# A change to a kernel

A Trainium2 kernel in raw Bass. Each change is traced through the code before it is run; then its result is given, and at the end why.

## The inputs

From the reference program:

~~~python
kernel_name = 'mk_conv_attn_hybrid_d2_conv_nhwc768_r4_fec9df'
~~~

The reference program's inputs, by name, type and shape:

~~~text
x: float32 [4, 16, 16, 192]
L0_conv_gate_w: float32 [8, 192]
L0_conv_fc1_w: float32 [8, 512, 192]
L0_conv_fc1_b: float32 [8, 512]
L0_conv_fc2_w: float32 [8, 192, 512]
L0_conv_fc2_b: float32 [8, 192]
L0_conv_w1_w: float32 [512, 192]
L0_conv_w1_b: float32 [512]
L0_conv_w3_w: float32 [512, 192]
L0_conv_w3_b: float32 [512]
L0_conv_w2_w: float32 [192, 512]
L0_conv_w2_b: float32 [192]
L1_attn_w_qkv: float32 [576, 192]
L1_attn_w_out: float32 [192, 192]
L1_attn_b_out: float32 [192]
L1_ffn_w_gate: float32 [192, 16]
L1_ffn_expert_bias: float32 [16]
L1_ffn_wg: float32 [16, 192, 384]
L1_ffn_wu: float32 [16, 192, 384]
L1_ffn_wd: float32 [16, 384, 192]
L1_ffn_swg: float32 [192, 384]
L1_ffn_swu: float32 [192, 384]
L1_ffn_swd: float32 [384, 192]
~~~

## The kernel

This version passes the check below. Parts that the changes do not touch are left out, as marked.

~~~python
from contextlib import ExitStack
import numpy as np
import concourse.bass as bass
from concourse import mybir
ALU = mybir.AluOpType
ACT = mybir.ActivationFunctionType
AXX = mybir.AxisListType.X
F32 = mybir.dt.float32
F32R = mybir.dt.float32r
I32 = mybir.dt.int32
U32 = mybir.dt.uint32
P = 128
IMAGES, TOKENS_IMG = 4, 256
T = IMAGES * TOKENS_IMG
NT = T // P
C = 192
CH = 96
NCH = C // CH
GROUP = C // 32
HEADS, D = 12, 16
HG = 32
HPC = P // HG
HC = HEADS // HPC
QKC = 2 * HC
HALF = T // 2
TOPK = 2
# ... lines 27 to 30 left out
EMPTY_ROW = 8192
C_IDENT = 0
C_GAVG = C_IDENT + P
C_TRI = C_GAVG + CH
C_IOTA = C_TRI + P
C_MASK = C_IOTA + P
C_TOK1 = C_MASK + TOKENS_IMG
C_BLK = C_TOK1 + TOPK * NT
C_SUBT = C_BLK + NB1 + 1
C_SUM = C_SUBT + NT * E1
C_LOW = C_SUM + P
C_ALL = C_LOW + 1
def constants():
# ... lines 44 to 55 left out
    c[:E1, C_SUBT:C_SUBT + NT * E1] = np.tile(e[:, None] < e[None, :], (1, NT))
# ... lines 57 to 61 left out
        self.l, self.E, self.NB, self.I, self.IC, self.hid = n, experts, blocks, inner, inner // P, hid
# ... lines 63 to 99 left out
def build(nc, d, out):
    with ExitStack() as ctx:
        def sb(name, shape, dt=F32):
            return ctx.enter_context(nc.sbuf_tensor(name, shape, dt))
        def sem(name):
            return ctx.enter_context(nc.semaphore(name))
        bank = ctx.enter_context(nc.psum_tensor("bank", [P, 8, 512], F32))
        xn_rows = [nc.dram_tensor(f"xn_rows{l}", [T, C], F32).ap() for l in range(2)]
        y_rows = [nc.dram_tensor(f"y_rows{l}", [TOPK * T, C], F32).ap() for l in range(2)]
        def by_tile(ap):
            return ap.rearrange("(j p) c -> p j c", p=P)
# ... lines 111 to 115 left out
        mask = const[:, C_MASK:C_MASK + TOKENS_IMG]
# ... lines 117 to 120 left out
        ones = sb("ones", [P, P])
        with nc.sbuf_tensor("w_first", [P, E1 * NCH * 2 * I1], F32) as w_first:
# ... lines 123 to 159 left out
        def w_parts(k, c, m):
            o = NCH * QKC * P + k * C if c is None else (k * QKC + c) * P
            return w_high[:, o:o + m], w_low[:, o:o + m]
# ... lines 163 to 165 left out
        EARLY = a // per_expert
        MIDDLE = (a + 3 * HC * T) // per_expert
        fc2_b = w_second[:, E0 * (I0 // P) * C:(E0 * (I0 // P) + E0) * C]
        w2_b = w_second[:, (E0 * (I0 // P) + E0) * C:(E0 * (I0 // P) + E0 + 1) * C]
        with nc.sbuf_tensor("scratch", [P, 4096], F32) as scratch:
            pass
        with nc.sbuf_tensor("xn_high", [P, NCH, T], F32R) as xn_high:
            with nc.sbuf_tensor("xn_low", [P, NCH, T], F32R) as xn_low:
# ... lines 174 to 177 left out
        TABLES = TOPK * NT * (P + 2 * (NB1 + 1))
        sb("behind_tables", [P, 4096 - TABLES])
        def scratch_at(o, *dims):
            n = int(np.prod(dims))
            ap = scratch[:, o:o + n]
            return ap.rearrange("p (a b) -> p a b", a=dims[0]) if len(dims) == 2 else ap.rearrange(
                "p (a b c) -> p a b c", a=dims[0], b=dims[1])
# ... lines 185 to 213 left out
        SCAN_PAD = NT // 2
        scan = sb("scan", [P, 3, SCAN_PAD + NT, E1])
        before = sb("before", [P, NT + 1, E1])
# ... lines 217 to 238 left out
        def y_back_at(ap, tiles):
            return ap.rearrange("p (k j c) -> p k j c", k=TOPK, j=tiles)
# ... lines 241 to 246 left out
        exp_first = sb("exp_first", [P, 1])
        exp_sum = sb("exp_sum", [P, 4, 4])
        exp_inv = sb("exp_inv", [P, 2, 4])
        o_inv = act_h[:, 0:TOKENS_IMG]
        q_high = [act_h, hid_t]
        e1 = [w_first[:, o:o + 4 * TOKENS_IMG].rearrange("p (a b) -> p a b", a=4)
              for o in (0, 4 * TOKENS_IMG)] + [scratch_at(2048, 4, TOKENS_IMG)]
        LATE = -(-2 * 4 * TOKENS_IMG // per_expert)
# ... lines 255 to 266 left out
        x_tok_in, s_fc2b, x_biased = sem("x_tok_loaded"), sem("fc2_bias_loaded"), sem("x_biased")
        act_c, dve_c, pool_c = sem("act_own"), sem("dve_own"), sem("pool_own")
        chan_ready, dev_ready = sem("chan_stats_ready"), sem("chan_dev_ready")
        gmean_ps, gvar_ps = sem("group_mean_in_psum"), sem("group_var_in_psum")
        var_ready, std_ready = sem("var_ready"), sem("std_ready")
        xn_t_ready = sem("xn_t_ready")
        tp_ps = sem("norm_transposed_in_psum")
        tp_out = sem("norm_transposes_copied")
        xn_stored = sem("xn_rows_stored")
        xn_tok_ready = sem("xn_tok_ready")
        layers = []
        for l, (E, NB, I) in enumerate(((E0, NB0, I0), (E1, NB1, I1))):
            layers.append(Layer(l, E, NB, I, (hid0, hid1)[l], sem))
        L0, L1 = layers
        qk_ps, v_ps, v_out = sem("qk_in_psum"), sem("v_in_psum"), sem("v_copied")
        high_ready, parts_ready = sem("qk_high_part_ready"), sem("qk_parts_ready")
        sc_ps, nmax_ready, e1_ready, att_ready = (
            sem("scores_in_psum"), sem("neg_max_ready"), sem("exp_ready"), sem("att_ready"))
        att_t_ps, p2_ready, av_ps = sem("att_t_in_psum"), sem("p2_ready"), sem("av_in_psum")
        o_raw_ready, spread_ps = sem("o_raw_ready"), sem("sums_in_psum")
        o_ready, proj_ps, x_new = sem("o_ready"), sem("proj_in_psum"), sem("x_updated")
        out_done = sem("out_stored")
        def chained(eng, s):
            n = [0]
            def step(ins):
                n[0] += 1
                ins.then_inc(s, 1)
            def join():
                eng.wait_ge(s, n[0])
            def go(ins):
                step(ins)
                join()
            return step, join, go
        N_HEADS = IMAGES * HEADS
        N_PAIRS = N_HEADS // 2
        N_CHUNKS = N_HEADS // HPC
        PAIRS_CHUNK = HPC // 2
        VALUES, SPREAD, PROJECT = 1, 2, 3
        def chunk_at(p, lag):
            c = (p - lag + 1) // PAIRS_CHUNK - 1
            return None if (p - lag + 1) % PAIRS_CHUNK or c < 0 or c >= N_CHUNKS else c
        def image_at(p):
            c = chunk_at(p, PROJECT)
            return c // HC if c is not None and c % HC == HC - 1 else None
        STEPS = range(N_PAIRS + PROJECT)
        PASSES = ((0, 0), (1, 0), (0, 1))
        plan = {
            0: (["logits", (0, 0), (0, 1), "rows", (1, 0), "count", (1, 1), "rank", (2, 0), "expert", (2, 1), (3, 0),
                 (3, 1), "slots", (4, 0), (4, 1), (5, 0), (5, 1), (6, 0), (6, 1), "first rows", (7, 0), (7, 1)],
                ["best0", "best1", "top2", 0, "pads", 1, "ended", "expert", "blocks", "places", 2, "slots", 3, "weights", 4, "diag0", 5,
                 "diag1", 6, 7]),
            1: ([(0, 1), (1, 0), "count", (1, 1), "rank", (2, 0), (2, 1), "expert", (3, 0), "slots", (3, 1), (4, 0),
                 (4, 1), (5, 0), (5, 1), "first rows", "out0", "out1"],
                ["best0", "best1", "top2", "pads", 0, "ended", "blocks", "places", "expert", 1, "slots", 2, 3,
                 "weights", 4, 5]),
        }
        SUM_BANKS = ((0, 3, 4, 5, 6, 7, 3, 4), (2, 3, 4, 0, 5, 6, 7, 1))
        OWN = ((2, 3), (1, 3, 5))
        SUM_ORDER = ((2, 3, 0, 1, 4, 5, 6, 7), (1, 3, 5, 0, 2, 4, 6, 7))
        def sum_no(L, j):
            return SUM_ORDER[L.l].index(j) + 1
        def sum_at(L, j):
            return bank[:, SUM_BANKS[L.l][j], 0:C]
        SECOND_HALF = 3
        def bc(ap, axis, shape):
            return ap.unsqueeze(axis).to_broadcast(shape)
        block = ctx.enter_context(nc.Block())
        def bring_back(eng, L, k):
            for i in range(2):
                eng.wait_ge(L.scattered[i], 16 * ((L.NB + 1 - i) // 2))
            parts = len(y_back[L.l])
            for q in range(parts):
                eng.dma_start(y_back[L.l][q][:, k], by_tile(y_rows[L.l])
                              [:, k * NT + q * NT // parts:k * NT + (q + 1) * NT // parts]).then_inc(L.y_in[q], 16)
        @block.sync
        def _(sp):
# ... lines 343 to 371 left out
            sp.dma_start(w_second[:], d["down"]).then_inc(s_w1b, 16)
            sp.wait_ge(sc_ps, N_PAIRS)
            for e in range(EARLY, MIDDLE):
                sp.dma_start(wg_up[:, e], d["gate_up"][:, e]).then_inc(s_w1a, 16)
            sp.wait_ge(att_t_ps, N_PAIRS - 1)
            for e in range(LATE):
                sp.dma_start(wg_up[:, e], d["gate_up"][:, e]).then_inc(s_w1a, 16)
            sp.wait_ge(proj_ps, IMAGES)
            for e in range(MIDDLE, E1):
                sp.dma_start(wg_up[:, e], d["gate_up"][:, e]).then_inc(s_w1a, 16)
            bring_back(sp, L1, 0)
            for q in range(4):
                t = slice(q * NT // 4, (q + 1) * NT // 4)
                sp.wait_ge(L1.sum_ready, len(OWN[1]) + q + 1 if q < 3 else NT)
                sp.wait_ge(L1.own_sums, TOPK * min(q + 1, len(OWN[1])))
                sp.dma_start(by_tile(out)[:, t], x_tok[:, t]).then_inc(out_done, 16)
            sp.wait_ge(out_done, 16 * 4)
        def pool_blocks(pool, L):
            pool.wait_ge(L.slots_ready, 1)
            pool.wait_ge(xn_stored, 16 * (L.l + 1))
            def gather(b):
                pool.indirect_dma_start(
                    rows[b % 2][:], None, xn_rows[L.l],
                    bass.IndirectOffsetOnAxis(slot_tok[:, b:b + 1].bitcast(U32), 0),
                    bounds_check=T - 1, oob_is_err=False).then_inc(L.rows_in[b % 2], 16)
            def scatter(b):
                pool.wait_ge(L.y_ready, b + 1)
                pool.indirect_dma_start(
                    y_rows[L.l], bass.IndirectOffsetOnAxis(slot_row[:, b:b + 1].bitcast(U32), 0), y[b % 2][:], None,
                    bounds_check=TOPK * T - 1, oob_is_err=False).then_inc(L.scattered[b % 2], 16)
            AHEAD = 4
            for b in range(AHEAD):
                if b >= 2:
                    pool.wait_ge(L.rows_t_ps, b - 1)
                gather(b)
            for b in range(L.NB):
                scatter(b)
                if b + AHEAD <= L.NB:
                    pool.wait_ge(L.rows_t_ps, b + AHEAD - 1)
                    gather(b + AHEAD)
        @block.gpsimd
        def _(pool):
            fills = [(ones[:], 1.0), (rows[0][:], 0.0), (rows[1][:], 0.0),
                     (xn_t[CH:CH + 1, 1, :], 1.0), (rows_t[CH:CH + 1, 1, :], 1.0),
                     (v_tok[:, :, :, D:HG], 0.0), (v_tok[:, :, :, D:D + 1], 1.0),
                     (before[:, 0, :], 0.0), (scan[:], 0.0)]
            for n, (ap, v) in enumerate(fills):
                nc.gpsimd.memset(ap, v).then_inc(pool_c, 1)
                pool.wait_ge(pool_c, n + 1)
            pool.sem_inc(filled, 1)
            pool.wait_ge(x_tok_in, 32)
            nc.gpsimd.tensor_tensor(x_tok[:], x_tok[:], bc(w2_b, 1, [P, NT, C]), ALU.add).then_inc(x_biased, 1)
            pool_blocks(pool, L0)
            pool_blocks(pool, L1)
        def tp_bank(which, n):
            return 6 + n % 2 if which == 0 else (1, 2, 6, 7)[n] if which == 1 else (1, 2, 0, 7)[n]
        def act_norm_transposes(act, which, pairs):
            for n in pairs:
                act.wait_ge(tp_ps, which * (NT // 2) + n + 1)
                src = bank[:, tp_bank(which, n), :]
                if which == 0:
                    ins = nc.scalar.copy(xn_tok[:, 2 * n:2 * n + 2, :],
                                         src[:, 0:2 * C].rearrange("p (j c) -> p j c", c=C))
                else:
                    ins = nc.scalar.copy((xn_high if which == 1 else xn_t)[0:CH, :, 2 * n * P:(2 * n + 2) * P],
                                         src[0:CH].rearrange("p (k t) -> p k t", k=NCH))
                ins.then_inc(tp_out, 1)
        def act_std(act, which, half):
            act.wait_ge(var_ready, 2 * which + half)
            tiles = tok_rstd[:, half * NT // 2:(half + 1) * NT // 2]
            nc.scalar.sqrt(tiles, tiles).then_inc(std_ready, 1)
        def act_shared(act, L, s):
            ic = s % L.IC
            act.wait_ge(L.sh_a_ps, s + 1)
            if s >= 2:
                act.wait_ge(L.sh_h_ready, s - 1)
            if L.l == 0:
                ins = nc.scalar.activation(g_sh[s % 2][:], bank[:, 4 + s % 2, :], ACT.Gelu,
                                           bias=b13[:, 0, ic:ic + 1])
            else:
                ins = nc.scalar.activation(g_sh[s % 2][:], bank[:, 4 + s % 2, :], ACT.Silu)
            ins.then_inc(L.sh_g_ready, 1)
        def act_rows(act, L, b):
            act.wait_ge(L.rows_t_ps, b + 1)
            nc.scalar.copy(rows_t[0:CH], bank[0:CH, 0, 0:NCH * P].rearrange("p (k t) -> p k t", k=NCH)
                           ).then_inc(L.rows_t_ready, 1)
        def act_block(act, L, b):
            act.wait_ge(L.first_ps, b + 1)
            if L.l == 0:
                nc.scalar.activation(act_h[:], bank[:, 5, :], ACT.Gelu).then_inc(L.hid_ready, 1)
            else:
                if not isinstance(b, int) or b > 0:
                    act.wait_ge(L.hid_ready, b)
                nc.scalar.activation(act_g[:], bank[:, 5, 0:I1], ACT.Silu).then_inc(L.gate_act, 1)
# ... lines 466 to 479 left out
        def _(act):
# ... lines 481 to 496 left out
            for n in range(2 * QKC):
# ... lines 498 to 501 left out
                if c < HC:
                    if n >= 2:
                        act.wait_ge(parts_ready, n - 1)
                    ins = nc.scalar.copy(q_high[n % 2][:].bitcast(F32R), bank[:, n % 6, :])
                else:
                    ins = nc.scalar.mul(k_high[:, c - HC, half * HALF:(half + 1) * HALF], bank[:, n % 6, :],
                                        D ** -0.5)
                ins.then_inc(high_ready, 1)
            def exp_scores(p):
                act.wait_ge(nmax_ready, p + 1)
                if p >= 3:
                    act.wait_ge(att_t_ps, p - 2)
                for q in range(4):
                    ins = nc.scalar.activation(e1[p % 3][:, q, :], bank[:, 2 * (p % 2) + q // 2, (q % 2) * 256:(q % 2 + 1) * 256],
                                               ACT.Exp, bias=neg_max[:, p % 4, q:q + 1],
                                               accum_out=exp_sum[:, p % 4, q:q + 1])
                ins.then_inc(e1_ready, 1)
            def exp_att(p):
                act.wait_ge(att_t_ps, p + 1)
                if p >= 3:
                    act.wait_ge(av_ps, (p - 3) // PAIRS_CHUNK + 1)
                nc.scalar.activation(p2_t[p % 3].rearrange("p a b -> p (a b)"),
                                     bank[:, 4:6, :].rearrange("p a b -> p (a b)"), ACT.Exp).then_inc(p2_ready, 1)
            def out_copy(c):
                act.wait_ge(av_ps, c + 1)
                if c >= 2:
                    act.wait_ge(o_ready, c - 1)
                nc.scalar.copy(o_raw[:, c % 2, :], bank[:, 6, 0:TOKENS_IMG]).then_inc(o_raw_ready, 1)
            def value_copy(n):
                act.wait_ge(v_ps, n + 1)
                nc.scalar.copy(v_tok[:, 2 * n:2 * n + 2, :, 0:D].rearrange("p j h d -> p (j h) d"),
                               bank[:, 6 + n % 2, 0:2 * C].rearrange("p (m d) -> p m d", d=D)).then_inc(v_out, 1)
            act.wait_ge(filled, 1)
            nc.scalar.activation(exp_first[:], ones[:, 0:1], ACT.Exp)
            value_copy(0)
            exp_scores(0)
            value_copy(1)
            exp_scores(1)
            value_copy(2)
            value_copy(3)
            for p in STEPS:
                if p + 2 < N_PAIRS:
                    exp_scores(p + 2)
                if p == N_PAIRS:
                    act_std(act, 2, 0)
                if chunk_at(p, VALUES) is not None:
                    out_copy(chunk_at(p, VALUES))
                if p < N_PAIRS:
                    exp_att(p)
            act_norm_transposes(act, 2, (0, 1))
            act_std(act, 2, 1)
            act_norm_transposes(act, 2, (2, 3))
            act.wait_ge(xn_tok_ready, 2 * NT)
            act.dma_start(by_tile(xn_rows[1]), xn_tok[:]).then_inc(xn_stored, 16)
            for s in range(2 * L1.IC):
                act_shared(act, L1, s)
                if s == 1:
                    act.wait_ge(L1.gap_ready, 1)
                    nc.scalar.activation(gap_e[:], gap[:], ACT.Exp).then_inc(L1.gap_exp, 1)
            act_blocks(act, L1)
            bring_back(act, L1, 1)
        @block.vector
        def _(dve):
            v = nc.vector
            step, join, go = chained(dve, dve_c)
            for k in range(NCH):
                dve.wait_ge(s_x[k], 16)
# ... lines 569 to 574 left out
            dve.wait_ge(gmean_ps, 1)
            go(v.tensor_copy(grp_mean[:], bank[0:CH, 0, 0:NCH * IMAGES]))
            go(v.tensor_tensor(chan_dev[:], chan_mv[:, :, 0], grp_mean[:], ALU.subtract))
            go(v.tensor_tensor(chan_dev[:], chan_dev[:], chan_dev[:], ALU.mult))
            v.tensor_tensor(chan_dev[:], chan_dev[:], chan_mv[:, :, 1], ALU.add).then_inc(dev_ready, 1)
            dve.wait_ge(gvar_ps, 1)
            v.tensor_scalar(grp_rstd[:], bank[0:CH, 0, 64:64 + NCH * IMAGES], 1e-5, None, ALU.add
                            ).then_inc(var_ready, 1)
            dve.wait_ge(std_ready, 1)
            go(v.reciprocal(grp_rstd[:], grp_rstd[:]))
            for img in range(IMAGES):
                for k in range(NCH):
                    n = k * IMAGES + img
                    span = slice(img * TOKENS_IMG, (img + 1) * TOKENS_IMG)
                    v.tensor_scalar(xn_t[0:CH, k, span], x_t[:, k, span], grp_mean[:, n:n + 1],
                                    grp_rstd[:, n:n + 1], ALU.subtract, ALU.mult).then_inc(xn_t_ready, 1)
            def route(L, stage):
                E, NBP = L.E, L.NB + 1
# ... lines 593 to 605 left out
                elif stage == "top2":
                    v.tensor_tensor(gap[:], top8[:, :, 1], top8[:, :, 0], ALU.subtract).then_inc(L.gap_ready, 1)
                    join()
                    go(v.tensor_copy(choice[:], top8i[:, :, 0:TOPK]))
                    dve.wait_ge(s_tables, 16)
                    iota_e = bc(iota[:, 0:E], 1, [P, NT, E])
                    for k in range(TOPK):
                        step(v.tensor_tensor(picked[:, k, :, 0:E], iota_e,
                                             bc(choice[:, :, k], 2, [P, NT, E]), ALU.is_equal))
                    join()
                    dve.wait_ge(filled, 1)
                    go(v.tensor_tensor(scan[:, 0, SCAN_PAD:, 0:E], picked[:, 0, :, 0:E], picked[:, 1, :, 0:E], ALU.add))
                    for n, back in enumerate((1, 2, 4)):
                        dst = scan[:, n + 1, SCAN_PAD:, 0:E] if n < 2 else before[:, 1:, 0:E]
                        ins = v.tensor_tensor(dst, scan[:, n, SCAN_PAD:, 0:E],
                                              scan[:, n, SCAN_PAD - back:SCAN_PAD - back + NT, 0:E], ALU.add)
                        if n < 2:
                            go(ins)
                    ins.then_inc(L.before_ready, 1)
                elif stage == "weights":
# ... lines 626 to 657 left out
                elif stage == "expert":
                    dve.wait_ge(L.expert_ps, 1)
                    for g, size in enumerate(L.sizes):
                        v.tensor_scalar(blk_weights[:, g, 0:NBP], bank[0:1, 3, 264:264 + NBP], float(E - 1),
                                        float(size), ALU.min, ALU.mult).then_inc(L.expert_ready, 1)
                elif stage == "blocks":
                    n = TOPK * NT
# ... lines 665 to 675 left out
                elif stage == "slots":
# ... lines 677 to 680 left out
                    v.tensor_scalar(slot_tok[:, 0:NBP], slot_row[:, 0:NBP], EMPTY_ROW | (T - 1), None,
                                    ALU.bitwise_and).then_inc(L.slots_ready, 1)
            def shared(L, s):
                half, ic = s // L.IC, s % L.IC
                dve.wait_ge(L.sh_c_ps, s + 1)
                dve.wait_ge(L.sh_g_ready, s + 1)
                if L.l and half:
                    dve.wait_ge(xn_stored, 32)
                    dve.wait_ge(tp_ps, NT // 2 * 3)
                dst = L.hid[half][ic]
                if L.l == 0:
                    ins = v.scalar_tensor_tensor(dst, bank[:, 1 + s % 2, :], b13[:, 1, ic:ic + 1],
                                                 g_sh[s % 2][:], ALU.add, ALU.mult)
                else:
                    ins = v.tensor_tensor(dst, bank[:, 1 + s % 2, :], g_sh[s % 2][:], ALU.mult)
                ins.then_inc(L.sh_h_ready, 1)
            def add_tile(L, j):
                dve.wait_ge(L.sum_ps, sum_no(L, j))
                if L.l == 0 and sum_no(L, j) == 1:
                    dve.wait_ge(x_biased, 1)
                v.tensor_tensor(x_tok[:, j, :], x_tok[:, j, :], sum_at(L, j), ALU.add).then_inc(L.sum_ready, 1)
# ... lines 702 to 714 left out
            def w_low_parts():
                dve.wait_ge(w_high_ready, 1)
                for q in range(4):
                    q = slice(q * qkv_size // 4, (q + 1) * qkv_size // 4)
                    v.tensor_tensor(w_low[:, q], wqkv[:, q], w_high[:, q].bitcast(F32), ALU.subtract
                                    ).then_inc(w_low_ready, 1)
            def hid_copy(L, b):
                dve.wait_ge(L.hid_t_ps, b + 1)
                v.tensor_copy(hid_t[:, 0:L.I], bank[:, 7, 0:L.I]).then_inc(L.hid_t_ready, 1)
            def product(L, b):
                dve.wait_ge(L.up_ps, b + 1)
                dve.wait_ge(L.gate_act, b + 1)
                v.tensor_tensor(act_h[:, 0:I1], bank[:, 6, 0:I1], act_g[:], ALU.mult).then_inc(L.hid_ready, 1)
            def result(L, b, u, turn):
                if L.l == 0:
                    at = dve.value_load(blk_weights[0:1, 2, bass.ds(b, 1)], min_val=0, max_val=(E0 - 1) * C)
                dve.wait_ge(L.y_ps, b + 1)
                if not isinstance(turn, int) or turn > 0:
                    dve.wait_ge(L.scattered[u], turn * 16)
                if L.l:
                    ins = v.tensor_copy(y[u][:], bank[:, 1, 0:C])
                else:
                    ins = v.tensor_tensor(y[u][:], bank[:, 1, 0:C], fc2_b[:, bass.ds(at, C)], ALU.add)
                ins.then_inc(L.y_ready, 1)
# ... lines 739 to 767 left out
            def ln_stats(half):
                tiles = range(half * NT // 2, (half + 1) * NT // 2)
                for j in tiles:
                    step(v.bn_stats(tok_stats[:, j, :], x_tok[:, j, :]))
                join()
                for j in tiles:
                    step(v.bn_aggr(tok_mv[:, j, :], tok_stats[:, j, :]))
                join()
                t = slice(tiles[0], tiles[-1] + 1)
                v.tensor_scalar(tok_rstd[:, t], tok_mv[:, t, 1], 1e-5, None, ALU.add).then_inc(var_ready, 1)
            def ln_rows(which, half):
                tiles = range(half * NT // 2, (half + 1) * NT // 2)
                t = slice(tiles[0], tiles[-1] + 1)
                dve.wait_ge(std_ready, 2 * which + half)
                go(v.reciprocal(tok_rstd[:, t], tok_rstd[:, t]))
                for j in tiles:
                    v.tensor_scalar(xn_tok[:, j, :], x_tok[:, j, :], tok_mv[:, j, 0:1], tok_rstd[:, j:j + 1],
                                    ALU.subtract, ALU.mult).then_inc(xn_tok_ready, 1)
            def stage(L, s):
                if isinstance(s, int):
                    shared(L, s)
                else:
                    route(L, s)
            for s in plan[0][1]:
# ... lines 792 to 802 left out
            def xn_low_parts(pairs):
                for n in pairs:
                    dve.wait_ge(tp_out, NT // 2 + n + 1)
                    t = slice(2 * n * P, (2 * n + 2) * P)
                    v.tensor_tensor(xn_low[0:CH, :, t], bank[0:CH, tp_bank(1, n), :].rearrange("p (k t) -> p k t", k=NCH),
                                    xn_high[0:CH, :, t].bitcast(F32), ALU.subtract).then_inc(xn_low_ready, 1)
# ... lines 809 to 815 left out
            for n in range(2 * QKC):
# ... lines 817 to 819 left out
                span = slice(half * HALF, (half + 1) * HALF)
                dve.wait_ge(high_ready, n + 1)
                if c < HC:
                    ins = v.scalar_tensor_tensor(q_parts[:, c, span], q_high[n % 2][:], minus_low,
                                                 bank[:, n % 6, :], ALU.mult, ALU.add)
                else:
                    ins = v.scalar_tensor_tensor(k_low[:, c - HC, span], bank[:, n % 6, :], D ** -0.5,
                                                 k_high[:, c - HC, span].bitcast(F32), ALU.mult, ALU.subtract)
                ins.then_inc(parts_ready, 1)
            def neg_maximum(p):
                dve.wait_ge(sc_ps, p + 1)
                b = 2 * (p % 2)
                v.tensor_reduce(neg_max[:, p % 4, :], bank[:, b:b + 2, :].rearrange("p b (a k) -> p (b a) k", a=2),
                                AXX, ALU.max, negate=True).then_inc(nmax_ready, 1)
            neg_maximum(0)
            neg_maximum(1)
            def attention(p):
                dve.wait_ge(e1_ready, p + 1)
                go(v.reciprocal(exp_inv[:, p % 2, :], exp_sum[:, p % 4, :]))
                for q in range(4):
                    ins = v.scalar_tensor_tensor(e1[p % 3][:, q, :], e1[p % 3][:, q, :], exp_inv[:, p % 2, q:q + 1],
                                                 mask, ALU.mult, ALU.mult)
                    if q < 3:
                        step(ins)
                ins.then_inc(att_ready, 1)
            def out_norm(c):
                dve.wait_ge(spread_ps, c + 1)
                if c >= HC:
                    dve.wait_ge(proj_ps, c // HC)
                go(v.reciprocal(o_inv, bank[:, 7, 0:TOKENS_IMG]))
                v.tensor_tensor(o_t[:, c % HC, :], o_raw[:, c % 2, :], o_inv, ALU.mult
                                ).then_inc(o_ready, 1)
            def residual(img):
                dve.wait_ge(proj_ps, img + 1)
                go(v.tensor_tensor(x_tok[:, 2 * img:2 * img + 2, :], x_tok[:, 2 * img:2 * img + 2, :],
                                   bank[:, 7, 0:2 * C].rearrange("p (j c) -> p j c", c=C), ALU.add))
                dve.sem_inc(x_new, 1)
            for p in STEPS:
                if p < N_PAIRS:
                    attention(p)
                if p == 0:
                    neg_maximum(2)
                if p == N_PAIRS:
                    ln_stats(0)
                if chunk_at(p, SPREAD) is not None:
                    out_norm(chunk_at(p, SPREAD))
                if p + 3 < N_PAIRS:
                    neg_maximum(p + 3)
                if p == N_PAIRS + 1:
                    ln_rows(2, 0)
                if image_at(p) is not None:
                    residual(image_at(p))
            ln_stats(1)
            ln_rows(2, 1)
            for s in plan[1][1]:
                stage(L1, s)
            blocks(L1)
            for j in OWN[1]:
                add_tile(L1, j)
            for j in OWN[1]:
                add_own(L1, (j,))
                add_tile(L1, j - 1)
            for j in (6, 7):
                add_tile(L1, j)
        @block.tensor
        def _(pe):
            def tile(j):
                return slice(j * P, (j + 1) * P)
            def route(L, stage):
                E, NBP = L.E, L.NB + 1
                if stage == "count":
                    pe.wait_ge(L.before_ready, 1)
                    pe.matmul(bank[0:E, 3, 256:257], before[:, NT, 0:E], ones[:, 0:1],
                              start=True, stop=True).then_inc(L.count_ps, 1)
                elif stage == "rank":
                    pe.wait_ge(L.pads_ready, 1)
# ... lines 896 to 898 left out
                    subt = const[0:E, C_SUBT:C_SUBT + NT * E1].rearrange("p (j e) -> p j e", e=E1)[:, :, 0:E]
                    pe.matmul(dst, tri, scan[:, 0, SCAN_PAD:, 0:E], start=True, stop=False)
                    pe.matmul(dst, ones[:], before[:, 0:NT, 0:E], start=False, stop=False)
                    pe.matmul(dst, padded_b[0:E, :], subt, start=False, stop=True)
                    pe.matmul(bank[0:E, 3, 260:261], subt[:, 0, :], padded[0:E, :], start=True, stop=False)
                    pe.matmul(bank[0:E, 3, 260:261], ident[0:E, 0:E], padded[0:E, :], start=False, stop=True
                              ).then_inc(L.rank_ps, 1)
                elif stage == "expert":
                    pe.wait_ge(L.ended_ready, 1)
                    pe.matmul(bank[0:1, 3, 264:264 + NBP], ones[0:E, 0:1], ended[0:E, 0:NBP],
                              start=True, stop=True).then_inc(L.expert_ps, 1)
                elif stage == "slots":
                    n = TOPK * NT
# ... lines 912 to 918 left out
                    ins.then_inc(L.slots_ps, 1)
            def logits(L, j):
                rows_k = CH + 1 if L.l else CH
                if j == NT // 2:
                    pe.wait_ge(L.logits_read, 1)
                for k in range(NCH):
                    kr = rows_k if k == 1 else CH
                    ins = pe.matmul(bank[:, 3, j * L.E:(j + 1) * L.E], xn_t[0:kr, k, tile(j)],
                                    gate_w[L.l][0:kr, k, :], start=(k == 0), stop=(k == NCH - 1))
                if j % (NT // 2) == NT // 2 - 1:
                    ins.then_inc(L.logits_ps, 1)
            def shared(L, s, g):
                half, ic = s // L.IC, s % L.IC
                w = w13 if L.l == 0 else sh1
                bk, done = ((4, L.sh_a_ps), (1, L.sh_c_ps))[g]
                if s >= 2:
                    pe.wait_ge(L.sh_g_ready if g == 0 else L.sh_h_ready, s - 1)
                for k in range(NCH):
                    ins = pe.matmul(bank[:, bk + s % 2, :], w[:, k, g, ic * P:(ic + 1) * P],
                                    xn_t[0:CH, k, half * HALF:(half + 1) * HALF],
                                    start=(k == 0), stop=(k == NCH - 1))
                ins.then_inc(done, 1)
# ... lines 941 to 960 left out
            def add_experts(L, j):
                pe.wait_ge(L.diag_ready, TOPK * NT)
                tiles = NT // len(y_back[L.l])
                pe.wait_ge(L.y_in[j // tiles], 16 * TOPK)
                for k in range(TOPK):
                    ins = pe.matmul(sum_at(L, j), diag_w[:, k * NT + j, :], y_back[L.l][j // tiles][:, k, j % tiles, :],
                                    start=False, stop=(k == TOPK - 1))
                ins.then_inc(L.sum_ps, 1)
            def rows_transpose(L, b, u, n):
                pe.wait_ge(L.rows_in[u], (n + 1) * 16)
                for k in range(NCH):
                    ins = pe.transpose(bank[0:CH, 0, tile(k)], rows[u][:, k * CH:(k + 1) * CH], ident)
                ins.then_inc(L.rows_t_ps, 1)
            def weights(L, b, g):
                tensor, size = (w_first, w_second)[g], L.sizes[g]
                start = pe.value_load(blk_weights[0:1, g, bass.ds(b, 1)], min_val=0, max_val=(L.E - 1) * size)
                def part(rows, o, n):
                    return tensor[0:rows, o:o + (L.E - 1) * size + n][:, bass.ds(start, n)]
                return part
            def first(L, b, w):
                pe.wait_ge(L.rows_t_ready, b + 1)
                if L.l == 0:
# ... lines 983 to 986 left out
                    ins.then_inc(L.first_ps, 1)
                else:
                    for g, done in enumerate((L.first_ps, L.up_ps)):
                        for k in range(NCH):
# ... lines 991 to 993 left out
            def hid_transpose(L, b):
                pe.wait_ge(L.hid_ready, b + 1)
                for ic in range(L.IC):
                    ins = pe.transpose(bank[:, 7, tile(ic)], act_h[:, tile(ic)], ident)
                ins.then_inc(L.hid_t_ps, 1)
            def second(L, b, w, first_block=False):
                pe.wait_ge(L.hid_t_ready, b + 1)
                if not first_block:
                    pe.wait_ge(L.y_ready, b)
                for ic in range(L.IC):
                    ins = pe.matmul(bank[:, 1, 0:C], hid_t[:, tile(ic)],
                                    w(P, ic * C, C),
                                    start=(ic == 0), stop=(ic == L.IC - 1))
                ins.then_inc(L.y_ps, 1)
            def blocks(L):
# ... lines 1009 to 1012 left out
                if L.l == 0:
                    pe.wait_ge(s_fc1, 32)
                    pe.wait_ge(s_fc2, 16)
                else:
                    pe.wait_ge(s_w1a, 16 * E1)
                    pe.wait_ge(s_w1b, 16)
# ... lines 1019 to 1022 left out
                rows_transpose(L, 2, 0, 1)
                second(L, 0, weights(L, 0, 1), True)
                hid_transpose(L, 1)
                first(L, 2, weights(L, 2, 0))
                rows_transpose(L, 3, 1, 1)
                second(L, 1, weights(L, 1, 1))
                with pe.Fori(0, (L.NB - 3) // 2) as i:
                    w1 = weights(L, i * 2 + 3, 0)
                    for u in range(2):
                        b = i * 2 + (u + 3)
                        hid_transpose(L, b - 1)
                        first(L, b, w1)
                        w2 = weights(L, b - 1, 1)
                        rows_transpose(L, b + 1, u, i + 2)
                        if u == 0:
                            w1 = weights(L, b + 1, 0)
                        second(L, b - 1, w2)
                hid_transpose(L, L.NB - 1)
                second(L, L.NB - 1, weights(L, L.NB - 1, 1))
            def warm_up(n, columns):
                for _ in range(n):
                    pe.matmul(bank[:, 1, 0:columns], ones[:], bc(ones[:], 1, [P, columns // P, P]),
                              start=True, stop=True)
            pe.wait_ge(pool_c, 1)
            warm_up(4, 4 * P)
            warm_up(1, 2 * P)
            pe.wait_ge(s_const, 16)
            pe.wait_ge(chan_ready, NCH * IMAGES)
            pe.matmul(bank[0:CH, 0, 0:NCH * IMAGES], gavg, chan_mv[:, :, 0], start=True, stop=True
                      ).then_inc(gmean_ps, 1)
            warm_up(1, 2 * P)
            pe.wait_ge(dev_ready, 1)
            pe.matmul(bank[0:CH, 0, 64:64 + NCH * IMAGES], gavg, chan_dev[:], start=True, stop=True
                      ).then_inc(gvar_ps, 1)
            warm_up(2, 2 * P)
            pe.wait_ge(filled, 1)
            def stage(L, s):
                if isinstance(s, tuple):
                    if L.l == 0 and s == (0, 0):
                        pe.wait_ge(s_w13, 32)
                    if L.l == 0 and s[0] in (0, L.IC):
                        pe.wait_ge(xn_t_ready, NCH * IMAGES // 2 * (s[0] // L.IC + 1))
                    shared(L, *s)
                elif s == "first rows":
                    rows_transpose(L, 0, 0, 0)
                elif s in ("out0", "out1", "out2"):
                    out_tile(L, int(s[-1]))
                elif s == "logits":
                    pe.wait_ge(s_gate0, 16)
                    for j in range(NT):
                        if j % 2 == 0:
                            pe.wait_ge(xn_t_ready, NCH * (j // 2 + 1))
                        logits(L, j)
                elif s == "rows":
                    for n in range(NT // 2):
                        if n >= 2:
                            pe.wait_ge(tp_out, n - 1)
                        for m in range(2):
                            for k in range(NCH):
                                ins = pe.transpose(bank[:, tp_bank(0, n), (m * NCH + k) * CH:(m * NCH + k + 1) * CH],
                                                   xn_t[0:CH, k, tile(2 * n + m)], ident[0:CH, 0:CH])
                        ins.then_inc(tp_ps, 1)
                else:
                    route(L, s)
            for s in plan[0][0]:
                stage(L0, s)
            blocks(L0)
            def norm_transposes(which, half):
                for n in (2 * half, 2 * half + 1):
                    pe.wait_ge(xn_tok_ready, (which - 1) * NT + 2 * (n + 1))
                    for k in range(NCH):
                        for m in range(2):
                            ins = pe.transpose(bank[0:CH, tp_bank(which, n), (k * 2 + m) * P:(k * 2 + m + 1) * P],
                                               xn_tok[:, 2 * n + m, k * CH:(k + 1) * CH], ident)
                    ins.then_inc(tp_ps, 1)
# ... lines 1098 to 1110 left out
            for n in range(2 * QKC):
# ... lines 1112 to 1119 left out
                for k in range(NCH):
                    w, x = w_parts(k, c, P), [a[0:CH, k, half * HALF:(half + 1) * HALF] for a in (xn_high, xn_low)]
                    for g, h in PASSES:
                        ins = pe.matmul(bank[:, n % 6, :], w[g], x[h], start=(k == 0 and (g, h) == PASSES[0]),
                                        stop=(k == NCH - 1 and (g, h) == PASSES[-1]))
                ins.then_inc(qk_ps, 1)
            def scores(p):
                pair, img = (2 * p, 2 * p + 1), 2 * p // HEADS
                if p >= 2:
                    pe.wait_ge(e1_ready, p - 1)
                for qt in range(2):
                    q0 = img * TOKENS_IMG + qt * P
                    for part in (k_high, k_low):
                        for m in pair:
                            h = m % HEADS
                            r = slice(HG * (h % HPC), HG * (h % HPC + 1))
                            ins = pe.matmul(bank[:, m % 4, qt * 256:(qt + 1) * 256], q_parts[r, h // HPC, q0:q0 + P],
                                            part[r, h // HPC, img * TOKENS_IMG:(img + 1) * TOKENS_IMG],
                                            start=(part is k_high), stop=(part is k_low))
                ins.then_inc(sc_ps, 1)
            def values(n):
                if n >= 2:
                    pe.wait_ge(v_out, n - 1)
                for m in range(2):
                    for k in range(NCH):
                        w, x = w_parts(k, None, C), [a[0:CH, k, tile(2 * n + m)] for a in (xn_high, xn_low)]
                        for g, h in PASSES:
                            ins = pe.matmul(bank[:, 6 + n % 2, m * C:(m + 1) * C], x[h], w[g],
                                            start=(k == 0 and (g, h) == PASSES[0]),
                                            stop=(k == NCH - 1 and (g, h) == PASSES[-1]))
                ins.then_inc(v_ps, 1)
            pe.wait_ge(parts_ready, QKC + 4)
            scores(0)
            scores(1)
            for n in range(3):
                values(n)
            pe.wait_ge(parts_ready, 2 * QKC)
            scores(2)
            values(3)
            def att_transpose(p):
                pe.wait_ge(att_ready, p + 1)
                for m in range(2):
                    for kt in range(2):
                        for qt in range(2):
                            ins = pe.transpose(bank[:, 4 + m, (kt * 2 + qt) * P:(kt * 2 + qt + 1) * P],
                                               e1[p % 3][:, 2 * m + qt, tile(kt)], ident)
                ins.then_inc(att_t_ps, 1)
            def weigh_values(c):
                pe.wait_ge(p2_ready, PAIRS_CHUNK * (c + 1))
                if c == 0:
                    pe.wait_ge(v_out, NT // 2)
                if c:
                    pe.wait_ge(o_raw_ready, c)
                img = c // HC
                for kt in range(2):
                    for g in range(HPC):
                        p = c * PAIRS_CHUNK + g // 2
                        ins = pe.matmul(bank[g * HG:(g + 1) * HG, 6, 0:TOKENS_IMG],
                                        v_tok[:, 2 * img + kt, (c % HC) * HPC + g, :], p2_t[p % 3][:, 2 * (g % 2) + kt, :],
                                        start=(kt == 0), stop=(kt == 1))
                ins.then_inc(av_ps, 1)
            def spread_sums(c):
                pe.wait_ge(o_raw_ready, c + 1)
                if c and c % HC == 0:
                    pe.wait_ge(x_new, c // HC)
                elif c:
                    pe.wait_ge(o_ready, c)
                pe.matmul(bank[:, 7, 0:TOKENS_IMG], sum_rows, o_raw[:, c % 2, :], start=True, stop=True
                          ).then_inc(spread_ps, 1)
            def project(img):
                pe.wait_ge(o_ready, HC * (img + 1))
                if img == 0:
                    pe.wait_ge(s_attw, 16)
                for qt in range(2):
                    for k in range(HC):
                        ins = pe.matmul(bank[:, 7, qt * C:(qt + 1) * C], o_t[:, k, tile(qt)], wo[:, k, :],
                                        start=(k == 0), stop=(k == HC - 1))
                ins.then_inc(proj_ps, 1)
            def chunk_stages(p):
                if p:
                    pe.wait_ge(p2_ready, min(p, N_PAIRS))
                stages = ((SPREAD, spread_sums), (VALUES, weigh_values))
                for lag, stage_of in stages:
                    if chunk_at(p, lag) is not None:
                        stage_of(chunk_at(p, lag))
                if image_at(p) is not None:
                    project(image_at(p))
            def keep_busy(n):
                for _ in range(n):
                    pe.matmul(bank[:, 4, 0:TOKENS_IMG], ident, mask, start=True, stop=True)
            for p in range(N_PAIRS):
                if p + 3 < N_PAIRS:
                    scores(p + 3)
                chunk_stages(p)
                if chunk_at(p, VALUES) is None and image_at(p) is None:
                    keep_busy(2 if p < 3 else 1)
                att_transpose(p)
            chunk_stages(N_PAIRS)
            keep_busy(2)
            chunk_stages(N_PAIRS + 1)
            keep_busy(2)
            chunk_stages(N_PAIRS + 2)
            norm_transposes(2, 0)
            keep_busy(2)
            pe.wait_ge(tp_out, NT + 2)
            pe.wait_ge(s_sh1, 32)
            pe.wait_ge(s_gate1, 32)
            shared(L1, 0, 0)
            pe.wait_ge(x_new, IMAGES)
            norm_transposes(2, 1)
            for j in range(NT // 2):
                logits(L1, j)
            pe.wait_ge(tp_out, NT // 2 * 3)
            for j in range(NT // 2, NT):
                logits(L1, j)
            for s in plan[1][0]:
                stage(L1, s)
            blocks(L1)
            for j in range(2, NT):
                out_tile(L1, j)
            for j in range(NT):
                if j not in OWN[1]:
                    add_experts(L1, j)
_OUT = ((4, 16, 16, C), "float32")
def kernel(**inputs):
    import concourse.bacc as bacc
    from concourse.bass_utils import run_bass_kernel_spmd
    a = {k: np.asarray(v) for k, v in inputs.items()}
    def chunks(w):
        return w.reshape(NCH, CH, -1).transpose(1, 0, 2)
# ... lines 1250 to 1282 left out
    d = {k: nc.dram_tensor(f"in_{k}", v.shape, mybir.dt.from_np(v.dtype), kind="ExternalInput").ap()
         for k, v in arrays.items()}
    out = nc.dram_tensor("out_0", (T, C), F32, kind="ExternalOutput").ap()
# ... lines 1286 to 1289 left out
~~~

## The check

Each version is built for the chip and then run in the instruction-level simulator with its race detector on. The run must end, and the outputs must be finite and agree with the reference within bounds. A version can fail by a data race, a semaphore race, a deadlock, NaN or inf, wrong values, a read of memory that it has not written, or a refusal by the build. The simulator fills memory that was never written with NaN and refuses most reads of bytes that still belong to an earlier tile.

## Change 1, to the kernel above

~~~diff
--- before.py
+++ after.py
@@ -282,6 +282,8 @@
         high_ready, parts_ready = sem("qk_high_part_ready"), sem("qk_parts_ready")
         sc_ps, nmax_ready, e1_ready, att_ready = (
             sem("scores_in_psum"), sem("neg_max_ready"), sem("exp_ready"), sem("att_ready"))
+        exp_inv_ready, masked_ready, fourth_ready = (
+            sem("exp_inverse_ready"), sem("fourth_masked"), sem("fourth_product_ready"))
         att_t_ps, p2_ready, av_ps = sem("att_t_in_psum"), sem("p2_ready"), sem("av_in_psum")
         o_raw_ready, spread_ps = sem("o_raw_ready"), sem("sums_in_psum")
         o_ready, proj_ps, x_new = sem("o_ready"), sem("proj_in_psum"), sem("x_updated")
@@ -301,7 +303,7 @@
         N_PAIRS = N_HEADS // 2
         N_CHUNKS = N_HEADS // HPC
         PAIRS_CHUNK = HPC // 2
-        VALUES, SPREAD, PROJECT = 1, 2, 3
+        VALUES, COPY, SPREAD, NORM, PROJECT = 1, 2, 2, 3, 3
         def chunk_at(p, lag):
             c = (p - lag + 1) // PAIRS_CHUNK - 1
             return None if (p - lag + 1) % PAIRS_CHUNK or c < 0 or c >= N_CHUNKS else c
@@ -422,6 +424,16 @@
             pool.wait_ge(x_tok_in, 32)
             nc.gpsimd.tensor_tensor(x_tok[:], x_tok[:], bc(w2_b, 1, [P, NT, C]), ALU.add).then_inc(x_biased, 1)
             pool_blocks(pool, L0)
+            def fourth(p):
+                pool.wait_ge(e1_ready, p + 1)
+                nc.gpsimd.tensor_tensor(e1[p % 3][:, 3, :], e1[p % 3][:, 3, :], mask, ALU.mult
+                                        ).then_inc(masked_ready, 1)
+                pool.wait_ge(masked_ready, p + 1)
+                pool.wait_ge(exp_inv_ready, p + 1)
+                nc.gpsimd.tensor_scalar(e1[p % 3][:, 3, :], e1[p % 3][:, 3, :], exp_inv[:, p % 2, 3:4], None,
+                                        ALU.mult).then_inc(fourth_ready, 1)
+            for p in range(N_PAIRS):
+                fourth(p)
             pool_blocks(pool, L1)
         def tp_bank(which, n):
             return 6 + n % 2 if which == 0 else (1, 2, 6, 7)[n] if which == 1 else (1, 2, 0, 7)[n]
@@ -544,8 +556,8 @@
                     exp_scores(p + 2)
                 if p == N_PAIRS:
                     act_std(act, 2, 0)
-                if chunk_at(p, VALUES) is not None:
-                    out_copy(chunk_at(p, VALUES))
+                if chunk_at(p, COPY) is not None:
+                    out_copy(chunk_at(p, COPY))
                 if p < N_PAIRS:
                     exp_att(p)
             act_norm_transposes(act, 2, (0, 1))
@@ -835,11 +847,14 @@
             neg_maximum(1)
             def attention(p):
                 dve.wait_ge(e1_ready, p + 1)
-                go(v.reciprocal(exp_inv[:, p % 2, :], exp_sum[:, p % 4, :]))
-                for q in range(4):
+                if p >= 2:
+                    dve.wait_ge(fourth_ready, p - 1)
+                v.reciprocal(exp_inv[:, p % 2, :], exp_sum[:, p % 4, :]).then_inc(exp_inv_ready, 1)
+                dve.wait_ge(exp_inv_ready, p + 1)
+                for q in range(3):
                     ins = v.scalar_tensor_tensor(e1[p % 3][:, q, :], e1[p % 3][:, q, :], exp_inv[:, p % 2, q:q + 1],
                                                  mask, ALU.mult, ALU.mult)
-                    if q < 3:
+                    if q < 2:
                         step(ins)
                 ins.then_inc(att_ready, 1)
             def out_norm(c):
@@ -861,8 +876,8 @@
                     neg_maximum(2)
                 if p == N_PAIRS:
                     ln_stats(0)
-                if chunk_at(p, SPREAD) is not None:
-                    out_norm(chunk_at(p, SPREAD))
+                if chunk_at(p, NORM) is not None:
+                    out_norm(chunk_at(p, NORM))
                 if p + 3 < N_PAIRS:
                     neg_maximum(p + 3)
                 if p == N_PAIRS + 1:
@@ -1039,22 +1054,13 @@
                         second(L, b - 1, w2)
                 hid_transpose(L, L.NB - 1)
                 second(L, L.NB - 1, weights(L, L.NB - 1, 1))
-            def warm_up(n, columns):
-                for _ in range(n):
-                    pe.matmul(bank[:, 1, 0:columns], ones[:], bc(ones[:], 1, [P, columns // P, P]),
-                              start=True, stop=True)
-            pe.wait_ge(pool_c, 1)
-            warm_up(4, 4 * P)
-            warm_up(1, 2 * P)
             pe.wait_ge(s_const, 16)
             pe.wait_ge(chan_ready, NCH * IMAGES)
             pe.matmul(bank[0:CH, 0, 0:NCH * IMAGES], gavg, chan_mv[:, :, 0], start=True, stop=True
                       ).then_inc(gmean_ps, 1)
-            warm_up(1, 2 * P)
             pe.wait_ge(dev_ready, 1)
             pe.matmul(bank[0:CH, 0, 64:64 + NCH * IMAGES], gavg, chan_dev[:], start=True, stop=True
                       ).then_inc(gvar_ps, 1)
-            warm_up(2, 2 * P)
             pe.wait_ge(filled, 1)
             def stage(L, s):
                 if isinstance(s, tuple):
@@ -1159,6 +1165,8 @@
             def att_transpose(p):
                 pe.wait_ge(att_ready, p + 1)
                 for m in range(2):
+                    if m == 1:
+                        pe.wait_ge(fourth_ready, p + 1)
                     for kt in range(2):
                         for qt in range(2):
                             ins = pe.transpose(bank[:, 4 + m, (kt * 2 + qt) * P:(kt * 2 + qt + 1) * P],
@@ -1196,24 +1204,24 @@
                                         start=(k == 0), stop=(k == HC - 1))
                 ins.then_inc(proj_ps, 1)
             def chunk_stages(p):
-                if p:
-                    pe.wait_ge(p2_ready, min(p, N_PAIRS))
                 stages = ((SPREAD, spread_sums), (VALUES, weigh_values))
                 for lag, stage_of in stages:
                     if chunk_at(p, lag) is not None:
                         stage_of(chunk_at(p, lag))
                 if image_at(p) is not None:
                     project(image_at(p))
-            def keep_busy(n):
+            def keep_busy(n, p2_done=0):
+                if p2_done:
+                    pe.wait_ge(p2_ready, p2_done)
                 for _ in range(n):
                     pe.matmul(bank[:, 4, 0:TOKENS_IMG], ident, mask, start=True, stop=True)
             for p in range(N_PAIRS):
                 if p + 3 < N_PAIRS:
                     scores(p + 3)
+                if p < 3:
+                    keep_busy(2, p)
+                att_transpose(p)
                 chunk_stages(p)
-                if chunk_at(p, VALUES) is None and image_at(p) is None:
-                    keep_busy(2 if p < 3 else 1)
-                att_transpose(p)
             chunk_stages(N_PAIRS)
             keep_busy(2)
             chunk_stages(N_PAIRS + 1)
@@ -1224,11 +1232,11 @@
             pe.wait_ge(tp_out, NT + 2)
             pe.wait_ge(s_sh1, 32)
             pe.wait_ge(s_gate1, 32)
-            shared(L1, 0, 0)
+            for j in range(NT // 2):
+                logits(L1, j)
             pe.wait_ge(x_new, IMAGES)
             norm_transposes(2, 1)
-            for j in range(NT // 2):
-                logits(L1, j)
+            shared(L1, 0, 0)
             pe.wait_ge(tp_out, NT // 2 * 3)
             for j in range(NT // 2, NT):
                 logits(L1, j)
~~~

### Trace

1. The diff, hunk by hunk.
 - Three semaphores are added: `exp_inv_ready`, `masked_ready`, `fourth_ready`.
 - Lags become `COPY = 2`, `NORM = 3`; `VALUES` 1, `SPREAD` 2 and `PROJECT` 3 stay.
 - Pool gains `fourth(p)` for 24 pairs: two in-place operations on `e1[p % 3][:, 3, :]`.
 - ACT moves `out_copy` (bank 6 to `o_raw`) from lag 1 to lag 2.
 - DVE `attention` waits on `fourth_ready`, signals `exp_inv_ready` and handles only q = 0..2.
 - DVE moves `out_norm` (bank 7) from lag 2 to lag 3.
 - PE loses `warm_up` (bank 1) and `pe.wait_ge(pool_c, 1)`.
 - `att_transpose` waits on `fourth_ready` before m = 1 (bank 5).
 - `chunk_stages` loses its `p2_ready` wait; `keep_busy` (bank 4) takes an optional one; `att_transpose(p)` now precedes `chunk_stages(p)`.
 - L1's first four `logits` (bank 3) and `shared(L1, 0, 0)` (bank 4) swap places.

2. Semaphores. Each new one has a single incrementing queue: DVE for `exp_inv_ready`, Pool for the other two. Values rise by one per pair, each wait for p + 1 matches pair p, and 24 increments are made in all. `attention` has two `step` calls left and `chained` counts them itself, so later `join` values stay right.

3. Pool's new operands. Is each legal and written? `e1`, `mask` and `exp_inv` are declared or viewed in SBUF, and no PSUM operand is present. `fourth(p)` waits for `e1_ready >= p + 1`, after ACT wrote `e1[p % 3]`. The second operation waits for the first with `pool.wait_ge(masked_ready, p + 1)`, and for the inverse with `exp_inv_ready`. `mask` was loaded with the later part of `const`, whose `s_tables` wait PE makes before the matmuls that feed the scores, so `e1_ready` carries that order.

4. Is `exp_inv` or `e1` overwritten too soon? `attention(2)` rewrites `exp_inv[:, 0]` after `fourth_ready >= 1`, so `fourth(0)` has finished reading. `attention(23)` waits for 22, so `fourth(21)` is done. `exp_scores(3)` rewrites `e1[0]` after `att_t_ps >= 1`, and `att_transpose(0)` waited for `fourth_ready >= 1`. Both reuses are ordered.

5. The lags, with PAIRS_CHUNK = 2. Chunk c has `weigh_values` at p = 2c + 2, `out_copy` and `spread_sums` at 2c + 3, `out_norm` at 2c + 4. Can they block one another? For c = 0: `weigh_values(0)` at p = 2 needs `p2_ready >= 2`, from `exp_att(1)`. `out_copy(0)` in ACT's p = 3 needs `av_ps >= 1`. `exp_att(3)` needs `av_ps >= 1` too, and `exp_att(5)` needs 2, given in PE's p = 4. `spread_sums(0)` follows `att_transpose(3)`, and `out_norm(0)` runs at DVE p = 4.
 Image 0: `out_norm(2)` and `project(0)` both fall at p = 8; DVE issues `attention(8)`, then `out_norm(2)`, and its `residual(0)` comes afterwards. `spread_sums(3)` at p = 9 waits for `x_new >= 1` from that residual. Last: c = 11 gives 24, 25, 26, all inside `STEPS` = range(27) and PE's three closing `chunk_stages`. No cycle appears.

6. Bank 6: `weigh_values(1)` at p = 4 waits for `o_raw_ready >= 1`, so the later copy is still covered. Bank 7: `spread_sums(c)` waits for `o_ready >= c` or `x_new`.

7. Banks 4 and 5. `att_transpose(p)` writes `bank[:, 4 + m, ...]`, and `exp_att(p)` on ACT reads `bank[:, 4:6, :]` and then increments `p2_ready`. What now stops `att_transpose(p)` from writing while `exp_att(p - 1)` still reads? The removed line was `pe.wait_ge(p2_ready, min(p, N_PAIRS))`, which ran ahead of every `att_transpose(p)` with p > 0.
 - p = 0: no earlier reader among these stages.
 - p = 1 and 2: `keep_busy(2, p)` waits for `p2_ready >= p`, so `exp_att(0)` and `exp_att(1)` are done.
 - p = 3: `if p < 3:` skips `keep_busy`. The needed value is `p2_ready >= 3`.

8. Do the remaining waits imply that value at p = 3? ACT's iteration 2 is `exp_scores(4)`, then `exp_att(2)`; iteration 3 starts with `exp_scores(5)`.
 - `chunk_stages(2)`, before on PE, runs `weigh_values(0)`, which waits for `p2_ready >= 2` only.
 - `scores(6)` waits for `e1_ready >= 5`, met by `exp_scores(4)`, issued ahead of `exp_att(2)`.
 - `att_ready >= 4` comes from `attention(3)`, which needs `e1_ready >= 4` (`exp_scores(3)`, iteration 1) and `fourth_ready >= 2`. DVE's work before it, up to `neg_maximum(5)`, needs `sc_ps >= 6` and nothing of `exp_att(2)`.
 - `fourth_ready >= 4` comes from `fourth(3)`: `e1_ready >= 4`, `exp_inv_ready >= 4`; again no `p2_ready`.
 So all of PE's waits can be met while `exp_att(2)` is reading banks 4 and 5, or has not begun.

9. Does another path close it later? At p = 4, `chunk_stages(3)` has waited for `o_raw_ready >= 1`; `out_copy(0)` is in ACT's iteration 3, before `exp_att(3)`. `scores(7)` waits for `e1_ready >= 6`, from `exp_scores(5)`, also before `exp_att(3)`. The needed `p2_ready >= 4` is awaited only in `weigh_values(1)`, now behind `att_transpose(4)`. At p = 23, `chunk_stages(22)` waited for 22, and `exp_att(22)` again remains unordered. The fault spans p = 3 to 23.

10. Its nature: PE writes and ACT reads the same bytes of banks 4 and 5. The Trainium skill's PSUM page says engines touching one bank and quadrant at once are not arbitrated: a collision is raised and the reader mostly gets wrong data. The overlap is also plausible in time. `e1_ready = 5` releases `scores(6)` and clears the ACT queue for `exp_att(2)` at the same moment, and that activation covers 1024 elements per partition. A late Pool result could delay bank 5, but m = 0 writes bank 4 with no wait on `fourth_ready >= 4`.

11. Remaining places. Removing `warm_up` drops `pool_c >= 1`, which guarded its read of `ones`; later users of `ones` follow `pe.wait_ge(filled, 1)`. The first `logits` of L1 need tokens 0..511 of `xn_t`, and `tp_out >= NT + 2` = 10 covers both transposed pairs; bank 3's scores were consumed long before. `shared(L1, 0, 0)` writes bank 4 after `weigh_values(11)` waited for `p2_ready >= 24`. `keep_busy(2)` after `chunk_stages(24)` is covered likewise.

12. Weighing. The added Pool path is ordered, the lags show no cycle, and values would be right under a kind schedule. The one fault is the missing order between `att_transpose(p)` and `exp_att(p - 1)` from p = 3, a write-after-read on PSUM banks 4 and 5. It would be met before any output is compared, so a data race is the forecast.

Verdict before the run: it fails with a data race (chance of passing: 4 in 100).

### Result

The version failed with a data race.

~~~text
PsumBankConflict: PSUM bank conflict (core 0): PE WRITE(bank) and the earlier Activation READ(bank) both use PSUM bank 4, partitions 0-31, and nothing orders them: the earlier instruction is Activation instruction #110 and engine PE is only synchronized with Activation instructions through #109.
Prior Instruction I-857 : ACT Activation wait:S[att_t_in_psum]>=3 out=[dt.float32@g_sh_set:[[1024, 128], [1, 1024]]] in=[dt.float32@bank_set+2048:[[4096, 128], [1, 1024]], 0, 1, 0] func=ActivationFunctionType.Exp  update:S[p2_ready]++1
Current Instruction I-2929 :  PE Matmult wait:S[att_ready]>=4 out=[dt.float32@bank_set+2048:[[4096, 128], [1, 128]]] in=[dt.float32@const_set:[[1041, 128], [1, 128]], dt.float32@w_first_set:[[24576, 128], [1, 128]]] start_tensor_calc=True stop_tensor_calc=True is_transpose=True tile_size=(128, 128) tile_position=(0, 0) 
~~~

## Trying a fix

Step 8 found this at p = 3: `att_ready` >= 4 releases PE I-2929 into bank 4, while Activation I-857, instruction #110, reads it as `exp_att(2)`; PE is synchronized only through #109. `att_transpose(p)` itself needs `p2_ready >= p`, covering both banks and every pair.

~~~diff
--- before.py
+++ after.py
@@ -1165,4 +1165,6 @@
             def att_transpose(p):
                 pe.wait_ge(att_ready, p + 1)
+                if p:
+                    pe.wait_ge(p2_ready, p)
                 for m in range(2):
                     if m == 1:
~~~

The wait places `exp_att(p - 1)` before both banks are rewritten. Its own needs are earlier: `att_t_ps >= p`, and at most the `weigh_values` issued in PE iteration p - 2, so no cycle appears. `keep_busy(2, p)` keeps its own wait for p = 1 and 2. No count or allocation changes. The remaining risk is a fault in the Pool path, the lags or the L1 swap that the early stop hid; those orders recount clean. Chance of passing: 89 in 100.

The patched version passed the check.

The run confirms that ordering `att_transpose(p)` behind `exp_att(p - 1)` removes the reported race and that no other fault stops this version; it was not run on a chip. The patch cures the fault and keeps every part of the change. It gives up only an overlap that was unsafe. At p = 1 and 2 it repeats the wait of `keep_busy(2, p)`. The same wait before the call `att_transpose(p)` in the loop would also serve.

## Why change 1 failed

A write to a PSUM bank has to be ordered after another engine's earlier read of the same bank and quadrant. The rule comes from the code, the message and the Trainium skill's PSUM page: two engines on one bank and quadrant are not arbitrated, so a chip run could be harmed (not run). Before the change, `chunk_stages(p)` ran ahead of each transpose and opened with `pe.wait_ge(p2_ready, min(p, N_PAIRS))` for p > 0. The change removed that wait, put a replacement only in `keep_busy(2, p)` for p = 1 and 2, and moved `chunk_stages(p)` behind the transpose.

The trace in hindsight. The forecast was right. Steps 7 and 8 decide the case and hold: the first found that `if p < 3:` leaves p = 3 without its wait, and the second showed that no remaining wait supplies that order. Recounted: at p = 3 the needed `p2_ready` is 3 against 2 awaited; at p = 23 it is 23 against 22. That the later pairs up to p = 23 were also exposed follows from the code; the failing run stopped before them. No second fault was named. The patched version keeps the Pool path, the new lags, the removal of the warm-up and the L1 swap, and its pass settles those doubts for the checker only. Nothing decisive rested on left-out lines.

To carry over. When a wait is moved into a helper that runs only for some loop trips, or a stage is moved ahead of it, recount at the first uncovered trip which wait still orders the next PSUM write after the other engine's read of that bank and quadrant.
